# A change to a kernel

A Trainium2 kernel in raw Bass. Each change is traced through the code before it is run; then its result is given, and at the end why.

## The inputs

From the reference program:

~~~python
kernel_name = 'mk_gnn_preln_d4_gnn_r8_9f9e7b'
~~~

The reference program's inputs, by name, type and shape:

~~~text
x: float32 [512, 512]
src: int32 [16384]
dst: int32 [16384]
L0_gnn_Wq: float32 [512, 512]
L0_gnn_bq: float32 [512]
L0_gnn_Wk: float32 [512, 512]
L0_gnn_bk: float32 [512]
L0_gnn_Wv: float32 [512, 512]
L0_gnn_bv: float32 [512]
L0_gnn_Wo: float32 [512, 512]
L0_gnn_bo: float32 [512]
L0_gnn_W1: float32 [512, 1024]
L0_gnn_b1: float32 [1024]
L0_gnn_W2: float32 [1024, 512]
L0_gnn_b2: float32 [512]
L0_gnn_g1: float32 [512]
L0_gnn_be1: float32 [512]
L0_gnn_g2: float32 [512]
L0_gnn_be2: float32 [512]
L1_gnn_wc: float32 [512, 512]
L1_gnn_wn: float32 [512, 512]
L1_gnn_bias: float32 [512]
L2_gnn_gate_W: float32 [512, 4]
L2_gnn_gate_b: float32 [4]
L2_gnn_Wl: float32 [4, 2, 512, 512]
L2_gnn_bl: float32 [4, 2, 512]
L2_gnn_Wr: float32 [4, 2, 512, 512]
L3_gnn_W: float32 [512, 512]
L3_gnn_b: float32 [512]
~~~

## The kernel

This version passes the check below. Parts that the changes do not touch are left out, as marked.

~~~python
from contextlib import ExitStack
import numpy as np
import concourse.bass as bass
from concourse import mybir
from concourse.alu_op_type import AluOpType as ALU
ACT = mybir.ActivationFunctionType
F32 = mybir.dt.float32
F32R = mybir.dt.float32r
F16 = mybir.dt.float16
BF16 = mybir.dt.bfloat16
I32 = mybir.dt.int32
AX_X = mybir.AxisListType.X
P = 128
EPS = 1e-5
TOP_K = 2
def build(nc, d, out):
    N, D = d["x"].shape
    E = d["src"].shape[0]
    NT = N // P
    DT = D // P
    FT = 2 * D // P
    CH = E // P
    HEADS = 8
    HD = D // HEADS
    PAIRS = HEADS // 2
    EXPERTS = d["L2_gnn_gate_W"].shape[1]
    SCALE = float(HD) ** -0.5
    HN = N // 2
    STEPS = 2 * NT
    DIRECT = 2
    HALF = N // 2
    DIGIT = 3
    ONE = 127 - 9
    UN = 8
    UW = 4
    ACT_CHUNKS = 4
    RING = 32
    SEGMENTS = CH // RING
    FAR = 2.0 ** 100
    W_SCALE = 2.0 ** (127 - ONE)
    assert N == D == 512 and NT == DT == 4 and HD == 64 and CH % RING == 0 and RING % UN == 0
    at = [-(-nc.sbuf_base // 32) * 32]
    def region(size):
        start = at[0]
        at[0] += size
        return start
    def place(name, shape, dt, offset):
        return nc.alloc_sbuf_tensor_at(name, shape, dt, offset=offset)
    MAT = NT * D * 4
    rW, rX, rH, rT, rCT, rQK, rVZ, rEP, rM = (region(k * MAT) for k in (6, 1, 1, 2, 2, 4, 4, 3, 1))
    rB, rBL, rS = region(4 * D * 4), region(2 * D * 4), region(2048 + 1280)
    stage = [place(f"w_stage{i}", [P, 4, D], F32, rW + i * MAT) for i in range(2)]
    w_hi = [place(f"w_hi{i}", [P, 4, D], F32R, rW + (2 + i) * MAT) for i in range(2)]
    w_lo = [place(f"w_lo{i}", [P, 4, D], F32R, rW + (4 + i) * MAT) for i in range(2)]
    x_sb = place("x_sb", [P, NT, D], F32, rX)
    h_sb = place("h_sb", [P, NT, D], F32, rH)
    w_q = place("w_q", [P, 4, D], F32, rW + 2 * MAT)
    w_k = place("w_k", [P, 4, D], F32, rW + 3 * MAT)
    w_o = place("w_o", [P, 4, D], F32, rW + 5 * MAT)
    w_v = place("w_v", [P, 4, D], F32, rT + MAT)
    T_sb = place("T_sb", [P, DT, N], F32, rT)
    att_sb = place("att_sb", [P, DT, N], F32, rT)
    T_hi = place("T_hi", [P, DT, N], F32R, rT)
    T_lo = place("T_lo", [P, DT, N], F32R, rT + MAT)
    ct_hi = place("ct_hi", [P, NT, N], F32R, rCT)
    ct_lo = place("ct_lo", [P, NT, N], F32R, rCT + MAT)
    loop_hi = place("loop_hi", [P, NT, N], F32R, rCT)
    loop_lo = place("loop_lo", [P, NT, N], F32, rCT + MAT)
    q_sb = place("q_sb", [P, PAIRS, N], F32, rQK)
    k_sb = place("k_sb", [P, PAIRS, N], F32, rQK + MAT)
    v_sb = place("v_sb", [P, NT, D], F32, rQK + 2 * MAT)
# ... lines 72 to 79 left out
    E_BUFS = 4
# ... lines 81 to 119 left out
    def little(name, shape, dt=F32):
        start = small[0]
        size = int(np.prod(shape[1:])) * (2 if dt == BF16 else 4)
        small[0] += -(-size // 32) * 32
        return place(name, shape, dt, start)
# ... lines 125 to 160 left out
    assert at[0] <= nc.sbuf_usable_end, (at[0], nc.sbuf_usable_end)
    def matrix(a, rows=slice(0, D), cols=slice(0, D)):
        return a[rows, cols].rearrange("(t p) n -> p t n", p=P)
    w1, w2 = d["L0_gnn_W1"], d["L0_gnn_W2"]
# ... lines 165 to 167 left out
    FIRST_EXPERT = len(units)
# ... lines 169 to 172 left out
    (W1A, W1B, W2A, W2B, WN, WC) = range(FIRST_EXPERT)
    W_LAST = len(units) - 1
# ... lines 175 to 180 left out
    def ln_no(k, t):
        return ln_order.index((k, t)) + 1
    out_order = [(k, t) for k in (LN0, LN3, LN4, LN5) for t in range(NT)]
    def ln_out_no(k, t):
        return out_order.index((k, t)) + 1
    T0, T1, T3, T4 = range(4)
    WHOLE = 1
    C_ROWS = (2, 3, 0, 1)
    def tr_no(k, t):
        return NT * k + t + 1
    def split_no(k, t):
        return NT * (k - T1) + t + 1
    ctx = ExitStack()
    with ctx:
        ps = ctx.enter_context(nc.psum_tensor("ps", [P, 8, 512], F32))
        def sem(name):
            return ctx.enter_context(nc.semaphore(name))
# ... lines 198 to 203 left out
        raw_in = {n: sem(f"w{n}_in") for n in "qkvo"}
# ... lines 205 to 237 left out
        q_done, q_made = sem("q_done"), sem("q_made")
        k_done, k_made = sem("k_done"), sem("k_made")
        v_done, v_made = sem("v_done"), sem("v_made")
        ones_made = sem("ones_made")
        zero_made = sem("zero_made")
        diag_made = sem("diag_made")
        coarse_made, max_read = sem("coarse_made"), sem("max_read")
        score_done, max_done, centred = sem("score_done"), sem("max_done"), sem("centred")
        exp_done, prob_done = sem("exp_done"), sem("prob_done")
        pv_done = sem("pv_done")
        att_made = sem("att_made")
        bo_added, b2_added, be2_added, bias1_added = sem("bo_added"), sem("b2_added"), sem("be2_added"), [sem(f"bias1_added{t}") for t in range(NT)]
        wo_done = sem("wo_done")
        c_tr, c_hi_made, c_lo_tr, c_lo_made = sem("c_tr"), sem("c_hi_made"), sem("c_lo_tr"), sem("c_lo_made")
        ff_done, ff_hi_made, ff_lo_made = sem("ff_done"), sem("ff_hi_made"), sem("ff_lo_made")
        w2_half_done, w2_done = sem("w2_half_done"), sem("w2_done")
        y2_read = sem("y2_read")
        beta_done, beta_hi_made, beta_lo_made = sem("beta_done"), sem("beta_hi_made"), sem("beta_lo_made")
        alpha_done, alpha_added = sem("alpha_done"), sem("alpha_added")
        gamma_done, x2_made = sem("gamma_done"), sem("x2_made")
# ... lines 258 to 282 left out
        for e in range(EXPERTS):
            w_spent += [(done, 4 * (e + 1)) for done in (hid_half_done, hid_done, z_done, own_done)]
        def w_free(u, first):
            if u < 2:
                return first
            if u == WN:
                return pv_done, 2 * STEPS
            return w_spent[u - 4] if u == WN + 2 else w_spent[u - 2]
        def home(u):
            return 2 if u == WN else u % 2
        def k_bank(j):
            return (4, 5, 6, 0)[j]
        def v_bank(t):
            return (2, 3, 1, 0)[t]
        def f32(t):
            return t.bitcast(F32)
        SLOT_BANK = (4, 6, 2)
        def slot_bank(i, g):
            return SLOT_BANK[(2 * i + g) % 3]
        def score_of(i, h):
            half = h // 2 % 2
            return ps[:, slot_bank(i, h // 4) + h % 2, half * HN:(half + 1) * HN]
        def group_scores(i, g):
            bank = slot_bank(i, g)
            return ps[:, bank:bank + 2, :].rearrange("p b (w n) -> p w b n", w=2)
        def wo_bank(t):
            return (6, 7, 4, 5)[t]
        def last_bank(t, half):
            return 0 if half == 1 else 4 + t
        def attended():
            return ps[:, 0:2, :].rearrange("p b (w n) -> p (b w) n", w=2)
        def probabilities(engine, i, heads):
            e = e_bufs[i % E_BUFS][:, heads]
            return engine.tensor_tensor(e, e, rsum[:, i % 2:i % 2 + 1, :].to_broadcast(list(e.shape)), ALU.mult)
        @block.sync
        def _(sp):
            for t in range(NT):
                sp.dma_start(x_sb[:, t, :], d["x"][t * P:(t + 1) * P, :]).then_inc(x_in[t], 16)
            sp.dma_start(w_q[:], matrix(d["L0_gnn_Wq"])).then_inc(raw_in["q"], 16)
            row_free = {B3: (v_made, NT)}
            def load_row(i):
                name, slot = rows_in[i]
                if i in row_free:
                    sp.wait_ge(*row_free[i])
                sp.dma_start(row[slot][:], d[name].unsqueeze(0).to_broadcast([P, D])).then_inc(row_in[slot], 16)
            def load_bl(e):
                if e >= 2:
                    sp.wait_ge(own_made, NT * (e - 1))
                sp.dma_start(row_bl[e % 2][:], d["L2_gnn_bl"][e, 1].unsqueeze(0).to_broadcast([P, D]))\
                  .then_inc(bl_in[e % 2], 16)
            def load_columns():
                with nc.allow_non_contiguous_dma("small per-partition vectors"):
                    for dst, src in ((bq, d["L0_gnn_bq"].rearrange("(j p) -> p j", p=P)),
                                     (bk, d["L0_gnn_bk"].rearrange("(j p) -> p j", p=P)),
                                     (b1[:], d["L0_gnn_b1"].rearrange("(j p) -> p j", p=P)),
                                     (gate_w[:], d["L2_gnn_gate_W"].rearrange("(t p) e -> p t e", p=P)),
                                     (gate_b[:], d["L2_gnn_gate_b"].unsqueeze(0).to_broadcast([P, EXPERTS]))):
                        sp.dma_start(dst, src).then_inc(cols_in, 16)
                    for e in range(EXPERTS):
                        sp.dma_start(bl0[:, e, :], d["L2_gnn_bl"][e, 0].rearrange("(j p) -> p j", p=P))\
                           .then_inc(cols_in, 16)
            sp.dma_start(w_k[:], matrix(d["L0_gnn_Wk"])).then_inc(raw_in["k"], 16)
            load_columns()
            sp.dma_start(w_v[:], matrix(d["L0_gnn_Wv"])).then_inc(raw_in["v"], 16)
            for i in (BV, GAMMA1, BETA1):
                load_row(i)
            sp.dma_start(w_o[:], matrix(d["L0_gnn_Wo"])).then_inc(raw_in["o"], 16)
            ahead = {W1B: [GAMMA2], FIRST_EXPERT + 1: [B3]}
            for u, src in enumerate(units):
                if u >= 2:
                    sp.wait_ge(lo_made, u - 1)
                sp.dma_start(stage[u % 2][:], src).then_inc(stage_in[u % 2], 16)
                for i in ahead.get(u, []):
                    load_row(i)
                if u in (WN, WC):
                    load_bl(u - WN)
                if u in (FIRST_EXPERT + 9, FIRST_EXPERT + 13):
                    load_bl((u - FIRST_EXPERT - 1) // 4)
            for t in range(NT - 1):
                sp.wait_ge(x4_made, t + 1)
                sp.dma_start(out[t * P:(t + 1) * P, :], x_sb[:, t, :]).then_inc(stored, 16)
            for half in range(2):
                sp.wait_ge(x4_made, NT + half)
                cols = slice(half * HN, (half + 1) * HN)
                sp.dma_start(out[(NT - 1) * P:NT * P, cols], x_sb[:, NT - 1, cols]).then_inc(stored, 16)
            sp.wait_ge(stored, 16 * (NT + 1))
        @block.gpsimd
        def _(gp):
# ... lines 371 to 380 left out
            def split_lo(u):
                gp.wait_ge(hi_made, u + 1)
                gp.wait_ge(*w_free(u, (wo_done, NT)))
                s, h = u % 2, home(u)
                gp.tensor_tensor(w_lo[h][:, 0:2], stage[s][:, 0:2], f32(w_hi[h][:, 0:2]), ALU.subtract)
                gp.tensor_tensor(w_lo[h][:, 2:4], stage[s][:, 2:4], f32(w_hi[h][:, 2:4]), ALU.subtract)\
                  .then_inc(lo_made, 1)
            def split_lo_tile(u, k):
                if k == 0:
                    gp.wait_ge(hi_made, u + 1)
                s = u % 2
                ins = gp.tensor_tensor(w_lo[s][:, k], stage[s][:, k], f32(w_hi[s][:, k]), ALU.subtract)
                if k == DT - 1:
                    ins.then_inc(lo_made, 1)
            def add_bias1(t):
                gp.wait_ge(ln_out, ln_out_no(LN3, t))
                gp.dma_start(x_sb[:, t, :], d["L1_gnn_bias"].unsqueeze(0).to_broadcast([P, D]), accum_op=ALU.add)\
                  .then_inc(bias1_added[t], 16)
            def rstd_of(k):
                for t in range(NT):
                    power(ln_no(k, t))
            def power(n):
                gp.wait_ge(ln_var, n)
                gp.tensor_tensor(rstd[:, n - 1:n], vareps[:, n - 1:n], half_neg, ALU.pow).then_inc(ln_rstd, 1)
            def add_row(name, target, done):
                gp.dma_start(target[:], d[name].unsqueeze(0).unsqueeze(0).to_broadcast([P, NT, D]),
                             accum_op=ALU.add).then_inc(done, 16)
# ... lines 408 to 410 left out
            gp.tensor_copy(inner_dst[:], inner[:, 1, :]).then_inc(edge_cast, 1)
            gp.tensor_copy(edge_m[:], inner[:]).then_inc(onehot_act, 1)
            power(ln_no(LN0, NT - 1))
            gp.wait_ge(part_made, 2)
            gp.tensor_tensor(part_no[:, 1, :], part_no[:, 0, :], part_no[:, 1, :], ALU.add).then_inc(part_made, 1)
            gp.wait_ge(part_made, 3)
            gp.tensor_scalar(edge_w[:].bitcast(I32), part_no[:, 1, :], DIGIT * 2.0 ** 23, ONE * 2.0 ** 23, ALU.mult,
                             ALU.add).then_inc(weight_made, 1)
            gp.wait_ge(total_ask, 1)
            for k in range(DT - 1):
                split_lo_tile(W1A, k)
            gp.wait_ge(sums_made, 1)
            split_lo_tile(W1A, DT - 1)
            gp.wait_ge(ln_out, ln_out_no(LN0, NT - 1))
            add_row("L0_gnn_be2", x_sb, be2_added)
            gp.wait_ge(tr_done, tr_no(T0, NT - 1))
            add_row("L0_gnn_bo", h_sb, bo_added)
            for i in range(1, STEPS):
                e, pairs = e_bufs[i % E_BUFS], pair_sums[i % 2]
                gp.wait_ge(sums_made, max(i - 1, 1))
                for g in range(2):
                    gp.wait_ge(exp_done, 2 * i + g + 1)
                    gp.tensor_tensor(pairs[:, :, 2 * g:2 * g + 2].rearrange("p n h -> p h n"), e[:, 4 * g:4 * g + 2],
                                     e[:, 4 * g + 2:4 * g + 4], ALU.add).then_inc(pairs_made, 1)
            rstd_of(LN1)
            gp.wait_ge(h_ready, NT)
            split_lo(W1B)
            gp.memset(ones[:], 1.0).then_inc(ones_made, 1)
            gp.wait_ge(pow_ask, 1)
            gp.tensor_tensor(isd[:], deg_1[:], half_neg.to_broadcast([P, NT]), ALU.pow).then_inc(pow_made, 1)
            gp.wait_ge(tr_done, tr_no(T1, NT - 1))
            add_row("L0_gnn_b2", h_sb, b2_added)
            split_lo(W2A)
            split_lo(W2B)
# ... lines 445 to 452 left out
            rstd_of(LN4)
            gp.wait_ge(tr_lo, split_no(T4, NT - 1))
            for u in range(FIRST_EXPERT + 1, W_LAST + 1):
                split_lo(u)
            rstd_of(LN5)
        @block.scalar
        def _(act):
            def split_hi(u):
                act.wait_ge(stage_in[u % 2], 16 * (u // 2 + 1))
                act.wait_ge(*w_free(u, ((q_done, DT), (k_done, DT))[u % 2]))
                nc.scalar.activation(w_hi[home(u)][:], stage[u % 2][:], ACT.Copy).then_inc(hi_made, 1)
            def normalise(k, t, dst, src, func):
                n = ln_no(k, t)
                act.wait_ge(ln_scale, ln_out_no(k, t))
                nc.scalar.activation(dst[:, t, :], src[:, t, :], func, scale=rstd[:, n - 1:n],
                                     bias=shift[:, n - 1:n]).then_inc(ln_out, 1)
            def transposed_hi(k, bank, only=None):
                for t in range(NT) if only is None else [only]:
                    act.wait_ge(tr_done, tr_no(k, t))
                    place_of = wo_bank(t) if k == T1 else bank + t
                    nc.scalar.activation(T_hi[:, :, t * P:(t + 1) * P],
                                         ps[:, place_of, :].rearrange("p (k n) -> p k n", k=DT),
                                         ACT.Copy).then_inc(tr_hi, 1)
            act.dma_start(edge_i[:, 0, :], d["src"].rearrange("(p c) -> p c", p=P)).then_inc(edges_in, 16)
            act.dma_start(edge_i[:, 1, :], d["dst"].rearrange("(p c) -> p c", p=P)).then_inc(edges_in, 16)
# ... lines 478 to 492 left out
            def whole_T(t):
                act.wait_ge(tr_done, tr_no(T0, t))
                nc.scalar.activation(T_sb[:, :, t * P:(t + 1) * P], ps[:, t, :].rearrange("p (k n) -> p k n", k=DT),
                                     ACT.Copy).then_inc(T_made, 1)
            for t in range(NT - 1):
                normalise(LN0, t, h_sb, x_sb, ACT.Relu)
# ... lines 499 to 507 left out
            for j in range(PAIRS):
                act.wait_ge(q_done, j + 1)
                nc.scalar.activation(q_sb[:, j, :], ps[:, j, :], ACT.Identity, bias=bq[:, j:j + 1])\
                  .then_inc(q_made, 1)
            packed_one_hots(2 * RING, RING)
            packed_one_hots(3 * RING, RING)
            for j in range(PAIRS):
                act.wait_ge(k_done, j + 1)
                nc.scalar.activation(k_sb[:, j, :], ps[:, k_bank(j), :], ACT.Identity, bias=bk[:, j:j + 1])\
                  .then_inc(k_made, 1)
            split_hi(W1A)
            act.wait_ge(digits_made, 1)
            nc.scalar.activation(ct_hi[:], digits[:], ACT.Copy, accum_out=checked[:, 0:1]).then_inc(ct_hi_made, 1)
            def exponentials(i):
                for g in range(2):
                    if i >= E_BUFS:
                        act.wait_ge(pv_done, 2 * (i - E_BUFS) + g + 1)
                    act.wait_ge(centred, 2 * i + g + 1)
                    heads = e_bufs[i % E_BUFS][:, g * HEADS // 2:(g + 1) * HEADS // 2]
                    nc.scalar.activation(heads.rearrange("p (w b) n -> p w b n", w=2), group_scores(i, g), ACT.Exp,
                                         scale=SCALE).then_inc(exp_done, 1)
            def attended_out(half):
                act.wait_ge(pv_done, 2 * NT * (half + 1))
                nc.scalar.activation(att_sb[:, :, half * HN:(half + 1) * HN], attended(), ACT.Copy)\
                  .then_inc(att_made, 1)
            def coarse_scores(i, g):
                act.wait_ge(score_done, 2 * i + g + 1)
                if i >= 1:
                    act.wait_ge(max_read, i)
                heads = s_bf[:, g * HEADS // 2:(g + 1) * HEADS // 2]
                nc.scalar.activation(heads.rearrange("p (w b) n -> p w b n", w=2), group_scores(i, g), ACT.Copy)\
                  .then_inc(coarse_made, 1)
            coarse_scores(0, 0)
            for i in range(STEPS):
                exponentials(i)
                if i == 0:
                    coarse_scores(1, 0)
                if DIRECT <= i + 1 < STEPS:
                    coarse_scores(i + 1, 1)
                if i == NT + 2:
                    attended_out(0)
                if i + 2 < STEPS:
                    coarse_scores(i + 2, 0)
            attended_out(1)
            for t in range(NT // 2):
                transposed_hi(T1, None, t)
            for n, s in enumerate(C_ROWS):
                act.wait_ge(c_tr, n + 1)
                nc.scalar.activation(c_hi[:, s, :], ps[:, s, :], ACT.Copy).then_inc(c_hi_made, 1)
            for t in range(NT // 2, NT):
                transposed_hi(T1, None, t)
            split_hi(W1B)
            for j in range(FT):
# ... lines 561 to 567 left out
            for t in range(NT):
                normalise(LN3, t, h_sb, x_sb, ACT.Relu)
                if t == 0:
# ... lines 571 to 573 left out
                    act.wait_ge(deg_done, 1)
                    nc.scalar.activation(inv_in_row[:], ps[:, 6, :], ACT.Copy).then_inc(deg_made, 1)
                transposed_hi(T3, 4, t)
                if t == NT - 2:
                    split_hi(WC)
            for t in range(NT):
                act.wait_ge(beta_done, t + 1)
                nc.scalar.activation(R_hi[:, t, :], ps[:, t, :], ACT.Copy).then_inc(beta_hi_made, 1)
            split_hi(FIRST_EXPERT)
            split_hi(FIRST_EXPERT + 1)
            for t in range(NT):
                normalise(LN4, t, h_sb, x_sb, ACT.Relu)
                act.wait_ge(ln_out, ln_out_no(LN4, t))
                nc.scalar.activation(R4_hi[:, t, :], h_sb[:, t, :], ACT.Copy).then_inc(hr_hi_made, 1)
                if t >= 1:
                    transposed_hi(T4, 0, t - 1)
            transposed_hi(T4, 0, NT - 1)
            for j in range(DT):
                act.wait_ge(agg_sum, j + 1)
                nc.scalar.activation(agg_hi[:, j, :], tmp[:, j, :], ACT.Copy).then_inc(agg_hi_made, 1)
                if j == 0:
                    act.wait_ge(gate_rows_done, 1)
# ... lines 596 to 599 left out
            for e in range(EXPERTS):
# ... lines 601 to 607 left out
                for t in range(NT):
                    act.wait_ge(z_done, NT * e + t + 1)
                    nc.scalar.activation(z_hi[:, t, :], ps[:, 4 + t, :], ACT.Copy).then_inc(z_hi_made, 1)
                split_hi(u + 4)
                if e == 0:
                    nc.scalar.activation(loop_hi[:], f32(c_hi[:]), ACT.Copy).then_inc(loop_copied, 1)
                if e == EXPERTS - 1:
                    act.wait_ge(bl_in[e % 2], 16 * (e // 2 + 1))
                    for t in range(NT):
                        act.wait_ge(x3_made, NT * e)
                        nc.scalar.activation(part[:, t, :], row_bl[e % 2][:], ACT.Copy, scale=gate[:, t, e:e + 1])                          .then_inc(bl_gated, 1)
                    break
                for t in range(NT):
# ... lines 621 to 627 left out
            for t in range(NT):
                nc.scalar.activation(tmp[:, t, :], row[b3_slot][:], ACT.Copy, scale=reach[:, t:t + 1])                  .then_inc(bias_row_made, 1)
            for t in range(NT):
                normalise(LN5, t, h_sb, x_sb, ACT.Relu)
                if t >= WHOLE:
                    act.wait_ge(ln_out, ln_out_no(LN5, t))
                    nc.scalar.activation(R_hi[:, t, :], h_sb[:, t, :], ACT.Copy).then_inc(last_hi_made, 1)
            for j in range(DT):
                act.wait_ge(mix_done, j + 1)
                nc.scalar.activation(agg_hi[:, j, :], ps[:, j, :], ACT.Copy).then_inc(mix_hi_made, 1)
        @block.vector
        def _(v):
            order = [0]
            def link(ins):
                order[0] += 1
                ins.then_inc(dve, 1)
                v.wait_ge(dve, order[0])
            def norm_stats(k, t, src):
                n = ln_no(k, t)
                link(nc.vector.bn_stats(stats[:], src[:, t, :]))
                link(nc.vector.bn_aggr(moments[:, n - 1, :], stats[:]))
                nc.vector.tensor_scalar(vareps[:, n - 1:n], moments[:, n - 1, 1:2], EPS,
                                        deg_1[:, t:t + 1] if k == LN5 else None, ALU.add,
                                        ALU.mult if k == LN5 else ALU.bypass).then_inc(ln_var, 1)
            def norm_shift(k, t):
                n = ln_no(k, t)
                v.wait_ge(ln_rstd, n)
                nc.vector.scalar_tensor_tensor(shift[:, n - 1:n], moments[:, n - 1, 0:1], -1.0, rstd[:, n - 1:n],
                                               ALU.mult, ALU.mult).then_inc(ln_scale, 1)
            def norm_scaled(k, t, gain, goal, base):
                n = ln_no(k, t)
                link(nc.vector.scalar_tensor_tensor(h_sb[:, t, :], h_sb[:, t, :], moments[:, n - 1, 0:1], gain[:],
                                                    ALU.subtract, ALU.mult))
                v.wait_ge(ln_rstd, n)
                return nc.vector.scalar_tensor_tensor(goal, h_sb[:, t, :], rstd[:, n - 1:n], base, ALU.mult, ALU.add)
            def wait_row(i):
                slot = rows_in[i][1]
                v.wait_ge(row_in[slot], 16 * (1 + sum(s == slot for _, s in rows_in[:i])))
                return row[slot]
            def transposed_lo(k, bank, t):
                v.wait_ge(tr_hi, split_no(k, t))
                cols = slice(t * P, (t + 1) * P)
                place_of = wo_bank(t) if k == T1 else bank + t
                nc.vector.tensor_tensor(T_lo[:, :, cols], ps[:, place_of, :].rearrange("p (k n) -> p k n", k=DT),
                                        f32(T_hi[:, :, cols]), ALU.subtract).then_inc(tr_lo, 1)
# ... lines 673 to 739 left out
                def whole_one_hots(s, c):
                    nc.vector.tensor_scalar(all_dst[:, s, :], iota_n[:], edge_f[:, 1, bass.ds(c, 1)], None,
                                            ALU.is_equal)
                    nc.vector.tensor_scalar(all_src[:, s, :], iota_n[:], edge_f[:, 0, bass.ds(c, 1)], None,
                                            ALU.is_equal).then_inc(all_onehot, 1)
# ... lines 745 to 765 left out
            def values_in(t):
                v.wait_ge(v_done, t + 1)
                nc.vector.tensor_tensor(v_sb[:, t, :], ps[:, v_bank(t), :], bv_row[:], ALU.add).then_inc(v_made, 1)
            values_in(0)
            def maxima(i):
                if i >= 1:
                    v.wait_ge(max_done, i)
                if i < DIRECT:
                    v.wait_ge(coarse_made, i + 1)
                    v.wait_ge(score_done, 2 * (i + 1))
                    nc.vector.tensor_tensor(s_max[:].rearrange("p (w b) n -> p w b n", w=2),
                                            s_bf[:, 0:4].rearrange("p (w b) n -> p w b n", w=2), group_scores(i, 1),
                                            ALU.max).then_inc(max_read, 1)
                else:
                    v.wait_ge(coarse_made, 2 * i)
                    nc.vector.tensor_tensor(s_max[:], s_bf[:, 0:4], s_bf[:, 4:8], ALU.max).then_inc(max_read, 1)
                v.wait_ge(max_read, i + 1)
                link(nc.vector.tensor_tensor(s_max[:, 0:2], s_max[:, 0:2], s_max[:, 2:4], ALU.max))
                if i >= 1:
                    v.wait_ge(centred, 2 * i)
                nc.vector.tensor_tensor(m_bf[:], s_max[:, 0], s_max[:, 1], ALU.max).then_inc(max_done, 1)
            maxima(0)
            values_in(1)
            def head_sum(i):
                e, r = e_bufs[i % E_BUFS], rsum[:, i % 2, :]
                if i == 0:
                    v.wait_ge(exp_done, 1)
                    nc.vector.tensor_tensor(half_sum[:, 0:2], e[:, 0:2], e[:, 2:4], ALU.add).then_inc(first_half, 1)
                    v.wait_ge(exp_done, 2)
                    link(nc.vector.tensor_tensor(half_sum[:, 2:4], e[:, 4:6], e[:, 6:8], ALU.add))
                    v.wait_ge(first_half, 1)
                    link(nc.vector.tensor_tensor(half_sum[:, 0:2], half_sum[:, 0:2], half_sum[:, 2:4], ALU.add))
                    nc.vector.tensor_tensor(r, half_sum[:, 0], half_sum[:, 1], ALU.add).then_inc(sums_made, 1)
                else:
                    v.wait_ge(pairs_made, 2 * i)
                    nc.vector.tensor_reduce(r, pair_sums[i % 2][:], AX_X, ALU.add).then_inc(sums_made, 1)
            def head_inverse(i):
                r = rsum[:, i % 2, :]
                v.wait_ge(sums_made, i + 1)
                nc.vector.reciprocal(r, r).then_inc(rinv_made, 1)
            def normalised(i):
                v.wait_ge(rinv_made, i + 1)
                if i < STEPS - 1:
                    probabilities(nc.vector, i, slice(0, HEADS)).then_inc(prob_done, 2)
                else:
                    probabilities(nc.vector, i, slice(0, HEADS // 2)).then_inc(prob_done, 1)
                    probabilities(nc.vector, i, slice(HEADS // 2, HEADS)).then_inc(prob_done, 1)
            head_sum(0)
            maxima(1)
            values_in(2)
            head_inverse(0)
            normalised(0)
            maxima(2)
            head_sum(1)
            values_in(3)
            head_inverse(1)
            for i in range(2, STEPS):
                if i + 1 < STEPS:
                    maxima(i + 1)
                normalised(i - 1)
                head_sum(i)
                head_inverse(i)
            normalised(STEPS - 1)
            g1_row, be1_row = wait_row(GAMMA1), wait_row(BETA1)
            def h1_start(t):
                v.wait_ge(wo_done, t + 1)
                v.wait_ge(bo_added, 16)
                link(nc.vector.tensor_tensor(h_sb[:, t, :], ps[:, wo_bank(t), :], h_sb[:, t, :], ALU.add))
                norm_stats(LN1, t, h_sb)
            def h1_finish(t):
                norm_scaled(LN1, t, g1_row, h_sb[:, t, :], be1_row[:]).then_inc(h_ready, 1)
            h1_start(0)
            h1_start(1)
            h1_finish(0)
            h1_finish(1)
            h1_start(2)
            transposed_lo(T1, None, 0)
            transposed_lo(T1, None, 1)
            h1_finish(2)
            h1_start(3)
            h1_finish(3)
            transposed_lo(T1, None, 2)
            transposed_lo(T1, None, 3)
            v.wait_ge(c_hi_made, NT)
            link(nc.vector.tensor_reduce(out_deg[:], f32(c_hi[:]), AX_X, ALU.add))
            for j in range(DT):
                v.wait_ge(ff_hi_made, j + 1)
                link(nc.vector.tensor_scalar(tmp[:, j, :], ps[:, j, :], b1[:, j:j + 1], 0.0, ALU.add, ALU.max))
                nc.vector.tensor_tensor(ff_lo[:, j, :], tmp[:, j, :], f32(ff_hi[:, j, :]),
                                        ALU.subtract).then_inc(ff_lo_made, 1)
            v.wait_ge(ff_lo_made, DT)
            for j in range(DT, FT):
                v.wait_ge(ff_hi_made, j + 1)
                link(nc.vector.tensor_scalar(tmp[:, j - DT, :], ps[:, j, :], b1[:, j:j + 1], 0.0, ALU.add, ALU.max))
                nc.vector.tensor_tensor(ff_lo[:, j, :], tmp[:, j - DT, :], f32(ff_hi[:, j, :]),
                                        ALU.subtract).then_inc(ff_lo_made, 1)
            with v.If(slow > 0):
                v.wait_ge(c_lo_tr, NT)
# ... lines 864 to 874 left out
            link(nc.vector.tensor_copy(isd_2[:, :, 0], isd[:]))
            nc.vector.tensor_tensor(isd_2[:, :, 1], isd[:], f32(isd_2[:, :, 0]), ALU.subtract).then_inc(isd_split, 1)
            v.wait_ge(ff_lo_made, FT)
            for t in range(NT):
# ... lines 879 to 881 left out
            def x1_finish(t):
                v.wait_ge(be2_added, 16)
                link(norm_scaled(LN2, t, g2_row, x_sb[:, t, :], x_sb[:, t, :]))
                norm_stats(LN3, t, x_sb)
# ... lines 886 to 909 left out
            link(nc.vector.tensor_copy(gw_hi, gate_w[:]))
            nc.vector.tensor_tensor(gw_lo, gate_w[:], f32(gw_hi), ALU.subtract).then_inc(gate_split, 1)
            nc.vector.tensor_tensor(fold[:], ident[:, 0:EXPERTS], ident[:, EXPERTS:2 * EXPERTS], ALU.add)              .then_inc(gate_split, 1)
            v.wait_ge(reach_out, 1)
# ... lines 914 to 922 left out
            def row_lo(t):
                v.wait_ge(hr_hi_made, t + 1)
                nc.vector.tensor_tensor(R4_lo[:, t, :], h_sb[:, t, :], f32(R4_hi[:, t, :]), ALU.subtract)\
                  .then_inc(hr_lo_made, 1)
# ... lines 927 to 946 left out
            def over_experts(a):
                return a[:].unsqueeze(2).to_broadcast([P, NT, EXPERTS])
# ... lines 949 to 968 left out
            def near_part(e, t):
                v.wait_ge(bl_gated, t + 1)
                v.wait_ge(near_done, NT * e + t + 1)
                nc.vector.scalar_tensor_tensor(part[:, t, :], ps[:, t, :], inv_gate[:, t:t + 1], part[:, t, :],
                                               ALU.mult, ALU.add).then_inc(near_added, 1)
            def last_own(e, t):
                v.wait_ge(own_done, NT * e + t + 1)
                v.wait_ge(near_added, t + 1)
                nc.vector.scalar_tensor_tensor(part[:, t, :], ps[:, 4 + t, :], gate[:, t, e:e + 1], part[:, t, :],
                                               ALU.mult, ALU.add).then_inc(expert_sum, 1)
# ... lines 979 to 1042 left out
            def last_row_lo(t):
                v.wait_ge(last_hi_made, t - WHOLE + 1)
                nc.vector.tensor_tensor(R_lo[:, t, :], h_sb[:, t, :], f32(R_hi[:, t, :]), ALU.subtract)\
                  .then_inc(last_lo_made, 1)
# ... lines 1047 to 1057 left out
            def finish(n, t, cols=slice(0, D), half=None):
                v.wait_ge(last_done, n)
                v.wait_ge(bias_row_made, t + 1)
                nc.vector.scalar_tensor_tensor(tmp[:, t, cols], ps[:, last_bank(t, half), cols], isd[:, t:t + 1],
                                               tmp[:, t, cols], ALU.mult, ALU.add).then_inc(last_sum, 1)
                v.wait_ge(last_sum, n)
                v.wait_ge(nan_added, t + 1)
                nc.vector.scalar_tensor_tensor(x_sb[:, t, cols], tmp[:, t, cols], 0.0, x_sb[:, t, cols], ALU.max,
                                               ALU.add).then_inc(x4_made, 1)
# ... lines 1067 to 1071 left out
        def _(pe):
            def mm3(goal, a_hi, a_lo, b_hi, b_lo, start, stop, **kw):
                nc.tensor.matmul(goal, a_hi, b_hi, start=start, stop=False, **kw)
                nc.tensor.matmul(goal, a_hi, b_lo, start=False, stop=False, **kw)
                return nc.tensor.matmul(goal, a_lo, b_hi, start=False, stop=stop, **kw)
            def weights(u):
                pe.wait_ge(lo_made, u + 1)
                return w_hi[home(u)], w_lo[home(u)]
            def col(t):
                return slice(t * P, (t + 1) * P)
            def transposes(bank, t):
                for j in range(DT):
                    last = nc.tensor.transpose(ps[:, bank, col(j)], h_sb[:, t, col(j)], ident[:])
                last.then_inc(tr_done, 1)
            def rows_tile(bank, t, w, done):
                for k in range(DT):
                    last = mm3(ps[:, bank, :], T_hi[:, k, col(t)], T_lo[:, k, col(t)], w[0][:, k, :],
                               w[1][:, k, :], k == 0, k == DT - 1)
                last.then_inc(done, 1)
            def sums_over_edges(bank, counts_hi, counts_lo, r_hi, r_lo, ready, value, together, done):
                def products(k, t):
                    goal = ps[:, bank + t, :]
                    nc.tensor.matmul(goal, counts_hi[:, k, col(t)], r_hi[:, k, :], start=k == 0, stop=False)
                    return nc.tensor.matmul(goal, counts_hi[:, k, col(t)], r_lo[:, k, :], start=False,
                                            stop=k == NT - 1)
# ... lines 1097 to 1112 left out
            def count_groups(first, count):
                for g in range(first, first + count):
                    pe.wait_ge(onehot, g + 1)
                    pe.wait_ge(onehot_act, g + 2)
                    for s in range(g * UN % RING, g * UN % RING + UN):
                        last = nc.tensor.matmul(ps[:, 7, 0:HALF], one_dst[:, s, :], one_src[:, s, :],
                                                start=False, stop=False, skip_group_check=True)
                    last.then_inc(onehot_used, 1)
            def plain_rows_tile(bank, t, src, w, done, steps=(0, 1, 2, 3)):
                for k in steps:
                    last = nc.tensor.matmul(ps[:, bank, :], src[:, k, col(t)], w[:, k, :], start=k == 0,
                                            stop=k == DT - 1)
                if k == DT - 1:
                    last.then_inc(done, 1)
            def values_part(t, *steps):
                plain_rows_tile(v_bank(t), t, T_sb, w_v, v_done, steps)
            def plain_columns_tile(bank, j, w, done):
                for k in range(DT):
                    last = nc.tensor.matmul(ps[:, bank, :], w[:, k, col(j)], T_sb[:, k, :], start=k == 0,
                                            stop=k == DT - 1)
                last.then_inc(done, 1)
            def blank(count):
                for _ in range(count):
                    nc.tensor.matmul(ps[:, 7, :], zeros[:, 0:P], zeros[:], start=True, stop=False,
                                     skip_group_check=True)
# ... lines 1138 to 1144 left out
            pe.wait_ge(T_made, NT)
            pe.wait_ge(raw_in["q"], 16)
            groups = 0
            for j, ready in enumerate((1, 1, 2, 2)):
                plain_columns_tile(j, j, w_q, q_done)
                count_groups(groups, ready)
                groups += ready
            pe.wait_ge(raw_in["k"], 16)
            for j, ready in enumerate((2, 2, 3, 3)):
                if k_bank(j) == 0:
# ... lines 1155 to 1158 left out
            pe.wait_ge(q_made, PAIRS)
            pe.wait_ge(raw_in["v"], 16)
            values_part(0, 0, 1, 2, 3)
            values_part(1, 0)
# ... lines 1163 to 1169 left out
                def count(slot, value, start):
                    pe.wait_ge(all_onehot, value)
                    for t in range(NT):
                        last = nc.tensor.matmul(ps[:, 4 + t, :], all_dst[:, slot, col(t)], all_src[:, slot, :],
                                                start=start, stop=False, skip_group_check=True)
                    last.then_inc(all_used, 1)
# ... lines 1176 to 1181 left out
            def twice(a):
                return a.unsqueeze(1).to_broadcast([P, 2, HN])
            def scores(i, g):
# ... lines 1185 to 1189 left out
                elif n > 2:
                    pe.wait_ge(exp_done, n - 2)
                q = slice(half * HN, (half + 1) * HN)
                for b in range(2):
# ... lines 1194 to 1200 left out
            def centre(i, g):
                pe.wait_ge(max_done, i + 1)
                for b in range(2):
                    last = nc.tensor.matmul(ps[:, slot_bank(i, g) + b, :], neg_ident[:], twice(m_bf[:]), start=False,
                                            stop=True, skip_group_check=True)
                last.then_inc(centred, 1)
            def values(i, part_no):
                mt = i % NT
                if i == 0:
                    pe.wait_ge(v_made, NT)
                if i == NT:
                    pe.wait_ge(att_made, 1)
                pe.wait_ge(prob_done, 2 * i + part_no + 1)
                for h in range(4 * part_no, 4 * part_no + 4):
                    rows = slice(HD * (h % 2), HD * (h % 2 + 1))
                    goal = ps[rows, h // 4, (h // 2 % 2) * HN:(h // 2 % 2 + 1) * HN]
                    last = nc.tensor.matmul(goal, v_sb[:, mt, h * HD:(h + 1) * HD], e_bufs[i % E_BUFS][:, h, :],
                                            start=mt == 0 and h % 4 < 2, stop=mt == NT - 1 and h % 4 >= 2,
                                            skip_group_check=True)
                last.then_inc(pv_done, 1)
            scores(0, 0)
            scores(0, 1)
# ... lines 1223 to 1237 left out
                if i + 2 < STEPS:
                    scores(i + 2, 0)
                if i == 0:
                    values_part(2, 2, 3)
                    values_part(3, 0)
                if i == 1:
                    values_part(3, 2, 3)
            values(STEPS - 3, 0)
            values(STEPS - 3, 1)
            pe.wait_ge(raw_in["o"], 16)
            plain_rows_tile(wo_bank(0), 0, att_sb, w_o, wo_done)
            plain_rows_tile(wo_bank(1), 1, att_sb, w_o, wo_done)
            values(STEPS - 2, 0)
            values(STEPS - 2, 1)
            def count_transposes(src, bank, s, done):
                for t in range(NT):
                    last = nc.tensor.transpose(ps[:, bank, col(t)], f32(src[:, t, col(s)]), ident[:])
                last.then_inc(done, 1)
            pe.wait_ge(exp_done, 2 * STEPS)
            values(STEPS - 1, 0)
            values(STEPS - 1, 1)
            for s in C_ROWS[:2]:
                count_transposes(ct_hi, s, s, c_tr)
            pe.wait_ge(att_made, 2)
            plain_rows_tile(wo_bank(2), 2, att_sb, w_o, wo_done)
            for t in range(NT // 2):
                pe.wait_ge(h_ready, t + 1)
                transposes(wo_bank(t), t)
            for s in C_ROWS[2:]:
                count_transposes(ct_hi, s, s, c_tr)
            plain_rows_tile(wo_bank(3), 3, att_sb, w_o, wo_done)
            pe.wait_ge(c_hi_made, NT)
            hi, lo = weights(W1A)
            for half in range(2):
                pe.wait_ge(tr_lo, split_no(T1, 2 * half + 1))
                n = slice(half * HN, (half + 1) * HN)
                for j in range(DT):
                    if half == 0 and j >= 2:
                        pe.wait_ge(h_ready, j + 1)
                        transposes(wo_bank(j), j)
# ... lines 1278 to 1312 left out
            def reached(t, counts, k, **kw):
                return nc.tensor.matmul(ps[:, 7, 2 * t:2 * t + 2], counts[:, k, col(t)], isd_2[:, k, :], **kw)
# ... lines 1315 to 1427 left out
                def own_rows(bank):
                    hi, lo = weights(FIRST_EXPERT + 4 * e + 3)
                    for t in range(NT):
                        for k in range(DT):
                            last = mm3(ps[:, bank + t, :], hid_hi[:, k, col(t)], hid_lo[:, k, col(t)], hi[:, k, :],
                                       lo[:, k, :], k == 0, k == DT - 1)
                        last.then_inc(own_done, 1)
# ... lines 1435 to 1471 left out
            def last_rows(t, j, half=None):
                pe.wait_ge(mix_lo_made, j + 1)
                n = slice(0, D) if half is None else slice(half * HN, (half + 1) * HN)
                return mm3(ps[:, last_bank(t, half), n], agg_hi[:, j, col(t)], agg_lo[:, j, col(t)], hi[:, j, n],
                           lo[:, j, n], j == 0, j == DT - 1)
# ... lines 1477 to 1486 left out
_INS = ["x", "src", "dst",
# ... lines 1488 to 1491 left out
def kernel(**inputs):
# ... lines 1493 to 1496 left out
    for name in _INS:
        a = np.ascontiguousarray(inputs[name])
        arrays[f"in_{name}"] = a
        d[name] = nc.dram_tensor(f"in_{name}", a.shape, mybir.dt.from_np(a.dtype), kind="ExternalInput").ap()
    out = nc.dram_tensor("out", arrays["in_x"].shape, F32, kind="ExternalOutput").ap()
# ... lines 1502 to 1505 left out
~~~

## The check

Each version is built for the chip and then run in the instruction-level simulator with its race detector on. The run must end, and the outputs must be finite and agree with the reference within bounds. A version can fail by a data race, a semaphore race, a deadlock, NaN or inf, wrong values, a read of memory that it has not written, or a refusal by the build. The simulator fills memory that was never written with NaN and refuses most reads of bytes that still belong to an earlier tile.

## Change 1, to the kernel above

~~~diff
--- before.py
+++ after.py
@@ -57,9 +57,10 @@
     w_q = place("w_q", [P, 4, D], F32, rW + 2 * MAT)
     w_k = place("w_k", [P, 4, D], F32, rW + 3 * MAT)
     w_o = place("w_o", [P, 4, D], F32, rW + 5 * MAT)
+    wo_hi = place("wo_hi", [P, 4, D], F32R, rW + 3 * MAT)
+    wo_lo = place("wo_lo", [P, 4, D], F32R, rW + 5 * MAT)
     w_v = place("w_v", [P, 4, D], F32, rT + MAT)
     T_sb = place("T_sb", [P, DT, N], F32, rT)
-    att_sb = place("att_sb", [P, DT, N], F32, rT)
     T_hi = place("T_hi", [P, DT, N], F32R, rT)
     T_lo = place("T_lo", [P, DT, N], F32R, rT + MAT)
     ct_hi = place("ct_hi", [P, NT, N], F32R, rCT)
@@ -245,7 +246,8 @@
         score_done, max_done, centred = sem("score_done"), sem("max_done"), sem("centred")
         exp_done, prob_done = sem("exp_done"), sem("prob_done")
         pv_done = sem("pv_done")
-        att_made = sem("att_made")
+        att_made, att_lo_made = sem("att_made"), sem("att_lo_made")
+        wo_hi_made, wo_lo_made = sem("wo_hi_made"), sem("wo_lo_made")
         bo_added, b2_added, be2_added, bias1_added = sem("bo_added"), sem("b2_added"), sem("be2_added"), [sem(f"bias1_added{t}") for t in range(NT)]
         wo_done = sem("wo_done")
         c_tr, c_hi_made, c_lo_tr, c_lo_made = sem("c_tr"), sem("c_hi_made"), sem("c_lo_tr"), sem("c_lo_made")
@@ -309,8 +311,9 @@
             return (6, 7, 4, 5)[t]
         def last_bank(t, half):
             return 0 if half == 1 else 4 + t
-        def attended():
-            return ps[:, 0:2, :].rearrange("p b (w n) -> p (b w) n", w=2)
+        def attended(t):
+            n = slice(t % 2 * P, (t % 2 + 1) * P)
+            return ps[:, 0:2, :].rearrange("p b (w n) -> p (b w) n", w=2)[:, :, n]
         def probabilities(engine, i, heads):
             e = e_bufs[i % E_BUFS][:, heads]
             return engine.tensor_tensor(e, e, rsum[:, i % 2:i % 2 + 1, :].to_broadcast(list(e.shape)), ALU.mult)
@@ -417,10 +420,13 @@
             gp.tensor_scalar(edge_w[:].bitcast(I32), part_no[:, 1, :], DIGIT * 2.0 ** 23, ONE * 2.0 ** 23, ALU.mult,
                              ALU.add).then_inc(weight_made, 1)
             gp.wait_ge(total_ask, 1)
+            gp.wait_ge(wo_hi_made, 1)
+            def wo_lo_tile(k):
+                gp.tensor_tensor(wo_lo[:, k], w_o[:, k], f32(wo_hi[:, k]), ALU.subtract).then_inc(wo_lo_made, 1)
             for k in range(DT - 1):
-                split_lo_tile(W1A, k)
+                wo_lo_tile(k)
             gp.wait_ge(sums_made, 1)
-            split_lo_tile(W1A, DT - 1)
+            wo_lo_tile(DT - 1)
             gp.wait_ge(ln_out, ln_out_no(LN0, NT - 1))
             add_row("L0_gnn_be2", x_sb, be2_added)
             gp.wait_ge(tr_done, tr_no(T0, NT - 1))
@@ -432,6 +438,10 @@
                     gp.wait_ge(exp_done, 2 * i + g + 1)
                     gp.tensor_tensor(pairs[:, :, 2 * g:2 * g + 2].rearrange("p n h -> p h n"), e[:, 4 * g:4 * g + 2],
                                      e[:, 4 * g + 2:4 * g + 4], ALU.add).then_inc(pairs_made, 1)
+            for k in range(DT):
+                if k % 2 == 0:
+                    gp.wait_ge(prob_done, 2 * (STEPS - 2) - 2 + k)
+                split_lo_tile(W1A, k)
             rstd_of(LN1)
             gp.wait_ge(h_ready, NT)
             split_lo(W1B)
@@ -459,7 +469,7 @@
         def _(act):
             def split_hi(u):
                 act.wait_ge(stage_in[u % 2], 16 * (u // 2 + 1))
-                act.wait_ge(*w_free(u, ((q_done, DT), (k_done, DT))[u % 2]))
+                act.wait_ge(*w_free(u, ((q_done, DT), (wo_done, NT))[u % 2]))
                 nc.scalar.activation(w_hi[home(u)][:], stage[u % 2][:], ACT.Copy).then_inc(hi_made, 1)
             def normalise(k, t, dst, src, func):
                 n = ln_no(k, t)
@@ -515,7 +525,9 @@
                 act.wait_ge(k_done, j + 1)
                 nc.scalar.activation(k_sb[:, j, :], ps[:, k_bank(j), :], ACT.Identity, bias=bk[:, j:j + 1])\
                   .then_inc(k_made, 1)
-            split_hi(W1A)
+            act.wait_ge(raw_in["o"], 16)
+            act.wait_ge(k_done, DT)
+            nc.scalar.activation(wo_hi[:], w_o[:], ACT.Copy).then_inc(wo_hi_made, 1)
             act.wait_ge(digits_made, 1)
             nc.scalar.activation(ct_hi[:], digits[:], ACT.Copy, accum_out=checked[:, 0:1]).then_inc(ct_hi_made, 1)
             def exponentials(i):
@@ -526,10 +538,9 @@
                     heads = e_bufs[i % E_BUFS][:, g * HEADS // 2:(g + 1) * HEADS // 2]
                     nc.scalar.activation(heads.rearrange("p (w b) n -> p w b n", w=2), group_scores(i, g), ACT.Exp,
                                          scale=SCALE).then_inc(exp_done, 1)
-            def attended_out(half):
-                act.wait_ge(pv_done, 2 * NT * (half + 1))
-                nc.scalar.activation(att_sb[:, :, half * HN:(half + 1) * HN], attended(), ACT.Copy)\
-                  .then_inc(att_made, 1)
+            def attended_out(t):
+                act.wait_ge(pv_done, 2 * NT * (t // 2 + 1))
+                nc.scalar.activation(T_hi[:, :, t * P:(t + 1) * P], attended(t), ACT.Copy).then_inc(att_made, 1)
             def coarse_scores(i, g):
                 act.wait_ge(score_done, 2 * i + g + 1)
                 if i >= 1:
@@ -542,13 +553,16 @@
                 exponentials(i)
                 if i == 0:
                     coarse_scores(1, 0)
+                    split_hi(W1A)
                 if DIRECT <= i + 1 < STEPS:
                     coarse_scores(i + 1, 1)
                 if i == NT + 2:
                     attended_out(0)
+                    attended_out(1)
                 if i + 2 < STEPS:
                     coarse_scores(i + 2, 0)
-            attended_out(1)
+            attended_out(2)
+            attended_out(3)
             for t in range(NT // 2):
                 transposed_hi(T1, None, t)
             for n, s in enumerate(C_ROWS):
@@ -799,6 +813,11 @@
                 else:
                     v.wait_ge(pairs_made, 2 * i)
                     nc.vector.tensor_reduce(r, pair_sums[i % 2][:], AX_X, ALU.add).then_inc(sums_made, 1)
+            def attended_lo(t):
+                cols = slice(t * P, (t + 1) * P)
+                v.wait_ge(att_made, t + 1)
+                nc.vector.tensor_tensor(T_lo[:, :, cols], attended(t), f32(T_hi[:, :, cols]), ALU.subtract)\
+                  .then_inc(att_lo_made, 1)
             def head_inverse(i):
                 r = rsum[:, i % 2, :]
                 v.wait_ge(sums_made, i + 1)
@@ -822,6 +841,9 @@
             for i in range(2, STEPS):
                 if i + 1 < STEPS:
                     maxima(i + 1)
+                if i == STEPS - 2:
+                    attended_lo(0)
+                    attended_lo(1)
                 normalised(i - 1)
                 head_sum(i)
                 head_inverse(i)
@@ -836,6 +858,8 @@
                 norm_scaled(LN1, t, g1_row, h_sb[:, t, :], be1_row[:]).then_inc(h_ready, 1)
             h1_start(0)
             h1_start(1)
+            attended_lo(2)
+            attended_lo(3)
             h1_finish(0)
             h1_finish(1)
             h1_start(2)
@@ -1209,7 +1233,7 @@
                 if i == 0:
                     pe.wait_ge(v_made, NT)
                 if i == NT:
-                    pe.wait_ge(att_made, 1)
+                    pe.wait_ge(att_lo_made, NT // 2)
                 pe.wait_ge(prob_done, 2 * i + part_no + 1)
                 for h in range(4 * part_no, 4 * part_no + 4):
                     rows = slice(HD * (h % 2), HD * (h % 2 + 1))
@@ -1244,9 +1268,20 @@
                     values_part(3, 2, 3)
             values(STEPS - 3, 0)
             values(STEPS - 3, 1)
-            pe.wait_ge(raw_in["o"], 16)
-            plain_rows_tile(wo_bank(0), 0, att_sb, w_o, wo_done)
-            plain_rows_tile(wo_bank(1), 1, att_sb, w_o, wo_done)
+            pe.wait_ge(wo_lo_made, DT)
+            pe.wait_ge(exp_done, 2 * STEPS - 2)
+            def wo_rows(t):
+                bank = ps[:, wo_bank(t), :]
+                pe.wait_ge(att_made, t + 1)
+                for k in range(DT):
+                    nc.tensor.matmul(bank, T_hi[:, k, col(t)], wo_hi[:, k, :], start=k == 0, stop=False)
+                    nc.tensor.matmul(bank, T_hi[:, k, col(t)], wo_lo[:, k, :], start=False, stop=False)
+                pe.wait_ge(att_lo_made, t + 1)
+                for k in range(DT):
+                    last = nc.tensor.matmul(bank, T_lo[:, k, col(t)], wo_hi[:, k, :], start=False, stop=k == DT - 1)
+                last.then_inc(wo_done, 1)
+            wo_rows(0)
+            wo_rows(1)
             values(STEPS - 2, 0)
             values(STEPS - 2, 1)
             def count_transposes(src, bank, s, done):
@@ -1258,14 +1293,13 @@
             values(STEPS - 1, 1)
             for s in C_ROWS[:2]:
                 count_transposes(ct_hi, s, s, c_tr)
-            pe.wait_ge(att_made, 2)
-            plain_rows_tile(wo_bank(2), 2, att_sb, w_o, wo_done)
+            wo_rows(2)
             for t in range(NT // 2):
                 pe.wait_ge(h_ready, t + 1)
                 transposes(wo_bank(t), t)
             for s in C_ROWS[2:]:
                 count_transposes(ct_hi, s, s, c_tr)
-            plain_rows_tile(wo_bank(3), 3, att_sb, w_o, wo_done)
+            wo_rows(3)
             pe.wait_ge(c_hi_made, NT)
             hi, lo = weights(W1A)
             for half in range(2):
~~~

### Trace

1. The hunks in order.
 - `wo_hi` is placed at `rW + 3 * MAT`, `wo_lo` at `rW + 5 * MAT`; `att_sb` goes.
 - Semaphores `att_lo_made`, `wo_hi_made`, `wo_lo_made` are added.
 - `attended(t)` takes 128 columns of banks 0 and 1.
 - GpSimd makes `wo_lo` first, and the W1A low part after the pair sums.
 - `split_hi` for unit 1 waits `(wo_done, NT)`.
 - ScalarE writes `wo_hi` where `split_hi(W1A)` stood, and that call moves into step 0.
 - ScalarE writes `T_hi` in four `attended_out(t)`; VectorE writes `T_lo` in `attended_lo(t)`.
 - `values` at `i == NT` waits `att_lo_made` 2.
 - `wo_rows` replaces `plain_rows_tile` for Wo, and the `att_made` 2 wait goes.

2. Weight bytes. MAT = 4·512·4 = 8192. Offset +3 holds `w_k`, `wo_hi`, `w_hi[1]`; +5 holds `w_o`, `wo_lo`, `w_lo[1]`; +2 holds `w_q`, `w_hi[0]`. Does `wo_hi` overwrite a live `w_k`? `act.wait_ge(k_done, DT)` orders it after all four K products. The source is covered by `act.wait_ge(raw_in["o"], 16)`. The subtraction is elementwise in place on w_o's bytes, after `wo_hi_made` 1, so ScalarE's read is finished. Each core works on its own partitions, so equal addresses cause no cross-core hazard. No further reader of raw `w_o` is printed. Closed.

3. W1B over these bytes. `split_hi(1)` waits `wo_done` 4, as does `split_lo(1)` through `w_free`. Both come after the last `wo_rows(3)` matmul. In the diff PE needs no W1B data before that point. Closed.

4. W1A. `split_hi(W1A)` waits `stage_in[0]` 16 and `q_done` 4; the load of unit 0 has no `lo_made` wait. GpSimd waits `prob_done` 10 at k=0 and 12 at k=2. VectorE adds 2 per step: 10 after `normalised(4)`, 12 after `normalised(5)`. GpSimd has already passed `exp_done` 16 for its pairs, and neither normalisation needs W1A. `lo_made` reaches 1 at k=3, which holds back the reload of `stage[0]` for unit 2. PE's `weights(W1A)` comes after the projection. LN1 powers follow these tiles, and nothing the tiles need depends on LN1. No cycle.

5. GpSimd start. It now waits `wo_hi_made` 1. ScalarE reaches that instruction after K evacuation, at the same position where `split_hi(W1A)` stood. `packed_one_hots` is partly left out and is not guessed at; the change alters nothing before it. The fourth low tile waits `sums_made` 1, from `head_sum(0)`, which needs `exp_done` 2. PE has not yet asked for `wo_lo_made`. Closed.

6. T region. `T_hi` shares `T_sb`; `T_lo` shares `w_v`. The first `attended_out(0)` waits `pv_done` 8, and `values(0)` waited `v_made` 4, so every V product has read `T_sb` and `w_v`. VectorE also waited `v_done` 4 in `values_in(3)` before `attended_lo(0)`. Other names on these bytes may stand in the omitted placement lines; none printed conflicts.

7. Can `values(4)` deadlock? STEPS = 8. PE waits `att_lo_made` 2. VectorE makes these at i=6 after `maxima(7)`, which wants `coarse_made` 14. The count runs (0,0)=1, (1,0)=2, (2,0)=3, (2,1)=4, and (i,1)=2i afterward, so 14 is `coarse_scores(7, 1)`. ScalarE issues that just before `attended_out(0)` at i=6. The former `att_made` wait already required those scores to exist ahead of `values(4)`. `maxima(7)` also needs `centred` 14, which `exponentials(6)` needed earlier. `normalised(4)` and `head_sum(5)` in the preceding VectorE iteration need exponentials 5 and pairs 5, neither behind `values(4)`. The body of `scores` is partly left out and is not needed here. No cycle.

8. PSUM reuse at halftime. `values(4)` starts banks 0 and 1 anew. `att_lo_made` 2 implies both VectorE reads, and each had waited its ScalarE write, so all four reads precede the overwrite. `attended(t)` has shape [P,4,128], matching `T_hi[:, :, cols]`; t=0,1 give columns 0–127 and 128–255 of half 0, and t=2,3 the same for half 1. `pv_done` targets are 8, 8, 16, 16. Values close.

9. ScalarE against VectorE. `attended_out(1)` is issued right after `attended_out(0)`, while `attended_lo(0)` starts at `att_made` 1. Nothing orders those two, and both read banks 0 and 1 in all quadrants. Tiles 3 and 2 repeat it. The Trainium skill's PSUM page counts reads against reads of one bank × quadrant as a collision on silicon, disjoint columns included. No bytes are written in PSUM by either, so this is not an ordinary read-write race. Whether the simulator's detector charges two reads is not shown. This stays open.

10. `wo_rows`. Banks 6 and 7 belong to n = 2i+g with n%3 = 1; the last is n=13. `exp_done` 14 covers it. n=14 uses banks 2,3 and n=15 uses 4,5. `wo_lo_made` 4 covers all low tiles. For each bank `start` is true once at k=0, then eleven matmuls accumulate and `stop` closes the last. Only the lo×lo term is absent. `att_made` t+1 and `att_lo_made` t+1 cover `T_hi` and `T_lo`. Operands are all F32R, written by ScalarE, VectorE and GpSimd instructions. `wo_rows(2)` uses bank 4 after `exp_done` 16, and `wo_rows(3)` uses bank 5, also free then.

11. Removed wait `att_made` 2. PE then writes banks 0 and 1 in `count_transposes` for `C_ROWS[2:]`. Are the reads for t=3 finished? PE first waits `h_ready` 1 and 2. On VectorE, `attended_lo(3)` stands before `h1_finish(0)`; that queue is strict FIFO and carries `v.wait_ge(att_made, 4)`. In addition, `h1_finish`'s linked pair and its own `ln_rstd` wait come later. FIFO issue alone is not a data fence; the inference uses the flush between VectorE instructions, which starts a later operation only after the earlier one has drained. `whole_one_hots` signals two instructions by the second's increment in the same way. Closed with that reliance stated.

12. Second-half cycle? `attended_lo(2)` follows `h1_start(0)` and `h1_start(1)`, needing `wo_done` 2, which PE issues before `values(6)`. `att_made` 3 needs `pv_done` 16, from `values(7)`, whose probabilities VectorE made before `h1_start`. `wo_rows(2)` then gets `att_lo_made` 3, and `h1_finish(0)` gets LN1 rstd from GpSimd after `h1_start`. It proceeds.

13. Overwrites by T1. `transposed_hi(T1, None, 0)` waits `tr_done` from PE work after `wo_rows(0)`. Columns 2 and 3 are transposed in the W1 loop, after `wo_rows(3)`. `transposed_lo` waits `tr_hi`. Old attended tiles are spent in every case.

14. Weighing. Values, counts and byte lifetimes close. The riskiest new access is the pair of reads in step 9, which can collide on silicon but writes nothing that another reads. The overwrite after them is closed by `pe.wait_ge(att_lo_made, NT // 2)`, and the second by `h_ready`. The forecast is a pass, with a bank-conflict report over the two readers as the main alternative.

Verdict before the run: it passes the check (chance of passing: 64 in 100).

### Result

The version failed with a data race.

~~~text
PsumBankConflict: PSUM bank conflict (core 0): DVE READ(ps) and the earlier Activation READ(ps) both use PSUM bank 0, partitions 0-31, and nothing orders them: the earlier instruction is Activation instruction #131 and engine DVE is only synchronized with Activation instructions through #130.
Prior Instruction I-797 : ACT Activation wait:S[pv_done]>=8 out=[dt.float32r@T_hi_64_set+128:[[2048, 128], [512, 4], [1, 128]]] in=[dt.float32@ps_set+128:[[4096, 128], [256, 4], [1, 128]], 0, 1, 0] func=ActivationFunctionType.Copy  update:S[att_made]++1
Current Instruction I-1996 : DVE TensorTensor wait:S[att_made]>=1 out=[dt.float32r@T_lo_65_set:[[2048, 128], [512, 4], [1, 128]]] in=[dt.float32@ps_set:[[4096, 128], [256, 4], [1, 128]], dt.float32@T_hi_64_set:[[2048, 128], [512, 4], [1, 128]]] op=AluOpType.subtract  update:S[att_lo_made]++1
~~~

## Trying a fix

Step 9 of the trace already found this. The prior instruction is `attended_out(1)`, Activation #131, reading columns from 128; the current one is `attended_lo(0)`, released by `att_made` 1, so synchronized only through #130. A repair can hold both VectorE reads of a pair until both ScalarE reads end, in the second half too.

~~~diff
--- before.py
+++ after.py
@@ -816,5 +816,5 @@
             def attended_lo(t):
                 cols = slice(t * P, (t + 1) * P)
-                v.wait_ge(att_made, t + 1)
+                v.wait_ge(att_made, 2 * (t // 2 + 1))
                 nc.vector.tensor_tensor(T_lo[:, :, cols], attended(t), f32(T_hi[:, :, cols]), ALU.subtract)\
                   .then_inc(att_lo_made, 1)
~~~

The targets become 2, 2, 4, 4, so each VectorE read of banks 0 and 1 follows both ScalarE reads of its half. ScalarE reaches counts 2 and 4 without any low tile of the same half, so no cycle appears. The main risk is a hidden fault: PE's overwrite in `C_ROWS[2:]` rests on `h_ready` and VectorE's order, and left-out lines may hold other users of the moved bytes. A pass is likelier than not. Chance of passing: 77 in 100.

The patched version passed the check.

The run confirms that the shared target removes the reported conflict and that no further fault shows in the simulator; the patched version was not run on a chip. The patch cures the fault. It gives up only the overlap of `attended_lo(0)` with `attended_out(1)`, and of `attended_lo(2)` with `attended_out(3)`. The targets of tiles 1 and 3 stay 2 and 4. The printed code shows no other place to mend.

## Why change 1 failed

Two engines may not access one PSUM bank and quadrant at once, reads and disjoint columns included. The rule comes from the message and from the Trainium skill's PSUM page, which reports `PSUM_COLLISION` and mostly wrong data for colliding readers if the accesses overlap on a chip. Before the change, one ScalarE instruction read banks 0 and 1 for each half, with no VectorE reader beside it.

The trace in hindsight. Step 9 found the exact pair and the right rule, then left it open with "Whether the simulator's detector charges two reads is not shown." Step 14 ranked it below a pass because it "writes nothing that another reads". The check's data race includes unordered bank conflicts, and the cited page counts reads against reads at disjoint columns. The printed waits, `pv_done` 8 for both evacuations and `att_made` 1 for the VectorE read, were enough to forecast a data race.

Step 11's conclusion held, but one reason is overstated. It says that a later VectorE operation starts only after the earlier one has drained, while the VectorE page says that a next operation that is not held starts earlier. The other part of the step carries the argument: `transposes(wo_bank(t), t)` follows `h_ready`, whose producer is issued only after a `link` wait on an instruction queued behind `attended_lo(3)`. That still relies on VectorE instructions completing in queue order. The patched version retains that sequence and passed.

To carry over. When one PSUM evacuation is split into several ScalarE instructions and a VectorE reader of the same bank is added, check that its wait covers every ScalarE access already free to run on the same bank and quadrant, even at disjoint columns and even if both only read.
